# A change to a kernel

A Trainium2 kernel in raw Bass. Each change is traced through the code before it is run; then its result is given, and at the end why.

## The inputs

From the reference program:

~~~python
kernel_name = 'mk_flamingo_gated_d2_seqx_r2_d05e49'
~~~

The reference program's inputs, by name, type and shape:

~~~text
x: float32 [2, 2048, 512]
ctx_1024: float32 [2, 77, 512]
mask_BxS2_bf0: bool [2, 77]
g_xattn: float32 [2]
g_ffn: float32 [2]
L0_xattn_W: float32 [512, 512]
L0_xattn_b: float32 [512]
L0_ffn_w_up: float32 [2048, 512]
L0_ffn_w_down: float32 [512, 2048]
L1_xattn_Wq: float32 [512, 512]
L1_xattn_bq: float32 [512]
L1_xattn_Wkv: float32 [512, 1024]
L1_xattn_bkv: float32 [1024]
L1_xattn_Wout: float32 [512, 512]
L1_xattn_bout: float32 [512]
L1_ffn_gate_w: float32 [2048, 512]
L1_ffn_up_w: float32 [2048, 512]
L1_ffn_down_w: float32 [512, 2048]
L1_ffn_s_in: float32 [1]
L1_ffn_s_in_down: float32 [1]
~~~

## The kernel

This version passes the check below. Parts that the changes do not touch are left out, as marked.

~~~python
import numpy as np
import concourse.bass as bass
from concourse import mybir
from contextlib import ExitStack
F32, F16, BF16, F8 = mybir.dt.float32, mybir.dt.float16, mybir.dt.bfloat16, mybir.dt.float8e4
U8, U16, U32 = mybir.dt.uint8, mybir.dt.uint16, mybir.dt.uint32
ALU = mybir.AluOpType
ACT = mybir.ActivationFunctionType
AX = mybir.AxisListType
P = 128
B, S, D = 2, 2048, 512
M = 77
F = 2048
KD = D // P
KF = F // P
TILES = 4
T = TILES * P
GROUPS = B * S // T
HEADS, HD = 16, 32
HC = P // HD
NC = HEADS // HC
BLOCK = 16
PIECES = F * D // (P * F)
LN_EPS, RMS_EPS = 1e-5, 1e-8
FP4_MAX, FP8_MAX = 6.0, 448.0
SHRINK = 2.0 ** -14
ROUND8 = 1.5 * 2.0 ** 20
FP4_PIECES = [(n, i) for n in range(3) for i in range(PIECES)]
QUANT_PARTS = 5
# ... lines 30 to 33 left out
UP_AT = {NORM2_AT + 3: 0, NORM2_AT + 4: 1, NORM2_AT + 5: 2}
VAR4_AT = TILES * NC + 3
X4_STEPS = {VAR4_AT + 2: (0, 1), VAR4_AT + 3: (2,), VAR4_AT + 4: (3,), VAR4_AT + 5: (4,)}
STEPS = max(TILES * NC + 10, NORM2_AT + 6)
CHUNKS = F // D
UP_SLOTS = TILES * CHUNKS
SLOT_DOWN = 2 * CHUNKS
SLOT_MS = {UP_SLOTS // 2 + 2: 0, UP_SLOTS + 2: 1}
# ... lines 42 to 46 left out
TILE_AT = (2, 9, 16, 23)
GU_AT = {TILE_AT[t] + n: 4 * t + n for t in range(TILES) for n in range(4)}
QUANT_AT = {TILE_AT[t] + 4 + i: (t, q) for t in range(TILES) for i, q in enumerate(((0, 1, 2), (3, 4)))}
POST_AT = {TILE_AT[t] + (10 if t < TILES - 1 else 7): t for t in range(TILES)}
SLOTS = max([SLOT_Q + NC] + [s + 2 for s in POST_AT]) + 1
TAIL_PARTS = ((0, 1), (2,), (3,), (4,))
PREP_SLOTS = SLOT_NORM3 + 3
PREPS = [(m, q) for m in range(len(FP4_PIECES)) for q in range(2, QUANT_PARTS)]
PREP_AT = {s: PREPS[len(PREPS) * s // PREP_SLOTS:len(PREPS) * (s + 1) // PREP_SLOTS] for s in range(PREP_SLOTS)}
POOL_MS = {UP_SLOTS // 2 + 2: 0, UP_SLOTS: 1}
HT_AFTER = {3: 0, 4: 1, 6: 2, 8: 3}
WT_AT = [16 * (TILES * min(m, 2 * PIECES) + max(m - 2 * PIECES, 0)) for m in range(len(FP4_PIECES) + 1)]
WT_DONE = WT_AT[-1]
RADD = bass.bass_isa.ReduceOp.add
RMAX = bass.bass_isa.ReduceOp.max
def build(nc, x, ctx_t, ctx_n, mask, gates, s_in_r, w0, w0_t, b0_c, w_up_t, w_dn_t, wq, bq_c, wkv, bk_c,
          bv_r, wout, bout_r, gate_w, up_w, down_w, out):
    with ExitStack() as ctx:
        def sb(name, shape, dt):
            return ctx.enter_context(nc.sbuf_tensor(name, shape, dt))
# ... lines 67 to 70 left out
        w_down = sb("w_down", [P, KF, D], BF16)
# ... lines 72 to 84 left out
        powers = sb("powers", [P, 2, TILES], F32)
        def cols(name, n):
            return sb(name, [P, n], F32)
        gate_in, tg = cols("gate_in", 4), cols("tg", 4)
        s_in = cols("s_in", 2)
        bq, bk, b0 = cols("bq", KD), cols("bk", KD), cols("b0", KD)
        b0_two = sb("b0_two", [P, KD, 2], F32)
        wsum, thr, nthr = cols("wsum", 3), cols("thr", 2), cols("nthr", 2)
        wmax, red = cols("wmax", 3), cols("red", 5)
        wgl, wsc, wg = cols("wgl", 3), cols("wsc", 3), cols("wg", 3)
        x_sc, x_g = cols("x_sc", 1), cols("x_g", 1)
        h_sc, h_g = cols("h_sc", 1), cols("h_g", 1)
        inv, half_cg, kap, kd = cols("inv", 4), cols("half_cg", 1), cols("kap", 1), cols("kd", 1)
        xin = sb("xin", [P, TILES, D], F32)
        xb = sb("xb", [P, TILES, D], F32)
        x3 = sb("x3", [P, TILES, D], F32)
        xt = [sb(f"xt{i}", [P, KD, T], F16) for i in range(2)]
        region = sb("region", [P, 2 * KF * T], F16)
        half = KF * T
        def f16_at(at, *dims):
            return region[:, at:at + dims[0] * dims[1]].rearrange("p (a b) -> p a b", a=dims[0])
        hn = [f16_at(i * 2 * F, 2, F) for i in range(2)]
# ... lines 107 to 109 left out
        def f32_at(at, n):
            return region[:, at:at + 2 * n].bitcast(F32)
# ... lines 112 to 138 left out
        hid = sb("hid", [P, F], F32)
        pair = sb("pair", [P, 2, F], F16)
        code_all, hq = pair[:, 0, :], pair[:, 1, :].bitcast(BF16)
        spare = pair[:, :, :].rearrange("p r f -> p (r f)").bitcast(F32)
        xqt = sb("xqt", [P, TILES, KD, P], BF16)
        hqt = sb("hqt", [P, KF, P], BF16)
        th = sb("th", [P, 2, D], F32)
        NB = F // BLOCK
        amax, sc, ex, sr = (cols(n, NB) for n in ("amax", "sc", "ex", "sr"))
        sc_b = sb("sc_b", [P, 2 * NB], BF16)
        flat_down, flat_hqt = (a[:, :, :].rearrange("p a d -> p (a d)") for a in (w_down, hqt))
        xqt_rows = xqt[:, :, :, :].rearrange("p t k c -> p t (k c)")
        NW = PIECES * NB
        kept_w = [a[:, at:at + 2 * NW].bitcast(F32) for a, at in ((flat_down, 0), (flat_down, 2 * NW), (flat_hqt, 0))]
        scale_w = [a[:, at:at + 2 * NW] for a, at in ((flat_down, 4 * NW), (flat_down, 6 * NW), (flat_hqt, 2 * NW))]
        kept = [kept_w[n][:, i * NB:(i + 1) * NB] for n, i in FP4_PIECES]
        scale_b = [scale_w[n][:, 2 * i * NB:2 * (i + 1) * NB] for n, i in FP4_PIECES]
        piece_in = (hid[:, :], x3[:, :, :].rearrange("p t d -> p (t d)"))
        ct = xb[:, 0:2, :].rearrange("p a d -> p (a d)")[:, 0:KD * B * M].rearrange("p (k n) -> p k n", k=KD)
        et = g32[:, :, :].rearrange("p a d -> p (a d)")[:, 0:KD * B * M].rearrange("p (k n) -> p k n", k=KD)
        mask_b = xqt_rows[0:1, 2, :].bitcast(U8)[:, 0:B * M].rearrange("p (b m) -> p b m", b=B)
        w0_s = stage_w[:, 0:2048].rearrange("p (k d) -> p k d", k=KD)
        w0t_s = stage_w[:, 2048:4096].rearrange("p (k d) -> p k d", k=KD)
        wkv_s = stage_w[:, 4096:8192].rearrange("p (k d) -> p k d", k=KD)
        spare_w = spare.rearrange("p (k d) -> p k d", k=KD)
        hid_w = hid[:, :].rearrange("p (k d) -> p k d", k=KD)
        bank = [ctx.enter_context(nc.psum_tensor(f"bank{i}", [P, D], F32)) for i in range(8)]
        names = ("pool_step pool_const dve_step loaded_small loaded_w0 loaded_w0t loaded_b0 loaded_kv loaded_q "
                 "loaded_o loaded_up loaded_dn loaded_piece0 loaded_piece1 split wout_hi wout_lo ctx_psum ctx_done tern_part tern_done wsum_all "
                 "wmax_part wmax_all piece_read piece_codes wt_done tanh_done").split()
        per = dict(xin=32, var1=1, var2=1, var3=1, var4=2, rstd1=1, rstd2=1, rstd3=1, rstd4=2,
                   xn1=4, xn2=4, xn3=4, tr1=4, tr2=4, tr3=4, xh1=4, xh2=4, xh3=4, xl1=4, xl2=4, xl3=4,
                   sc1=4, nm1=4, ex1=4, p1t=4, p1h=4, p1l=4, o1=4, x1=4,
                   up=16, g32=16, hh=16, hl=16, sq=16, ms=2, rms=2, ht_even=64, ht_odd=64, dn=4, x2=4,
                   qp=4, q32=4, qh=4, ql=4, sc3=16, nm3=16, p3=16, p3t=16, p3h=16,
                   p3l=16, o3=16, on3=4, ott=4, oth=4, otl=4, out3=4, x3=4,
                   xq=2, xqt=32, gu=16, th=16, gate=16, hg=16, hid=16, hq=4, hqt=64, dn4=4,
                   out4=4, stored=32)
        ahead = dict(stored=per["stored"])
        sm = {n: ctx.enter_context(nc.semaphore("p_" + n)) for n in names}
        sg = {n: ctx.enter_context(nc.semaphore("g_" + n)) for n in per}
        def tile_at(n, lag):
            t, c = divmod(n - lag, NC)
            return t if c == NC - 1 and 0 <= t < TILES else None
        def tile1_at(n, lag):
            return START1.index(n - lag) if n - lag in START1 else None
        def want_ht(eng, g, t):
            want(eng, ("ht_even", "ht_odd")[t % 2], g, 32 * (t // 2 + 1))
        def want(eng, name, g, k=None):
            eng.wait_ge(sg[name], g * per[name] + (per[name] if k is None else k) + ahead.get(name, 0))
        x_g_ap = x.rearrange("b (g t p) d -> g b p t d", t=TILES // B, p=P)
        out_g_ap = out.rearrange("b (g t p) d -> g b p t d", t=TILES // B, p=P)
        block = ctx.enter_context(nc.Block())
        @block.sync
        def _(sp):
            def load(dst, src, name):
                sp.dma_start(dst, src).then_inc(sm[name], 16)
            def load_x(g):
                for b in range(B):
                    sp.dma_start(xin[:, 2 * b:2 * b + 2, :], x_g_ap[g, b]).then_inc(sg["xin"], 16)
            def chunks(w, k):
                return w.rearrange("(k p) d -> p k d", k=k)
            def load_piece(dst, n, i, m):
                name = f"loaded_piece{m % 2}"
                w = (gate_w, up_w, down_w)[n]
                if n < 2:
                    load(dst.rearrange("p (c d) -> p c d", c=TILES),
                         w.rearrange("(c p) d -> p c d", p=P)[:, TILES * i:TILES * (i + 1), :], name)
                else:
                    load(dst, w[i * P:(i + 1) * P, :], name)
# ... lines 209 to 229 left out
            for m, (n, i) in enumerate(FP4_PIECES):
                if m < 2:
                    sp.wait_ge(sm["ctx_done"], 2)
                else:
                    sp.wait_ge(sm["wmax_part"], m - 1)
                load_piece(piece_in[m % 2], n, i, m)
            def turn(m):
                n, i = FP4_PIECES[m]
                sp.wait_ge(sm["piece_codes"], m + 1)
                if n == 2:
                    sp.dma_start_transpose(w_down[:, :, i * P:(i + 1) * P], hq[:, :]).then_inc(sm["wt_done"], 16)
                else:
                    for t in range(TILES):
                        c = TILES * i + t
                        sp.dma_start_transpose((w_gate, w_gup)[n][:, :, c * P:(c + 1) * P],
                                               hq[:, t * D:(t + 1) * D]).then_inc(sm["wt_done"], 16)
            def turn_ht(g, t):
                done = ("ht_even", "ht_odd")[t % 2]
                for i, made in enumerate(("hh", "hl")):
                    want(sp, made, g, CHUNKS * (t + 1))
                    if t >= 2 and i == 0:
                        want(sp, "dn", g, t - 1)
                    sp.dma_start_transpose(ht[i][:, t % 2], hn[i][:, t % 2]).then_inc(sg[done], 16)
            for m, (n, i) in enumerate(FP4_PIECES):
                if m < 2:
                    sp.wait_ge(sm["wmax_part"], len(FP4_PIECES) - 1 + m)
                else:
                    sp.wait_ge(sm["piece_read"], m - 1)
                load_piece(piece_in[m % 2], n, i, m)
                if m >= 2:
# ... lines 260 to 266 left out
            def turn_x(g, h):
                want(sp, "xq", g, h + 1)
                if h:
                    want(sp, "xqt", g, 16)
                sp.dma_start_transpose(xqt[:, 2 * h:2 * h + 2].rearrange("p t k c -> p (t k) c"),
                                       hq[:, 2 * h * D:2 * (h + 1) * D]).then_inc(sg["xqt"], 16)
            def turn_h(g, t):
                want(sp, "hq", g, t + 1)
                if t:
                    want(sp, "dn4", g, t)
                sp.dma_start_transpose(hqt[:, :, :], hq[:, :]).then_inc(sg["hqt"], 16)
            def store(g, b):
                want(sp, "out4", g, 2 * b + 2)
                sp.dma_start(out_g_ap[g, b], x3[:, 2 * b:2 * b + 2, :]).then_inc(sg["stored"], 16)
            def turns(g, g1, g2):
                for h in range(2):
                    turn_x(g, h)
                if g1 is not None:
                    turn_ht(g1, 0)
                    turn_ht(g1, 1)
                turn_h(g, 0)
                if g1 is not None:
                    turn_ht(g1, 2)
                    turn_ht(g1, 3)
                turn_h(g, 1)
                store(g, 0)
                turn_h(g, 2)
                if g2 is not None:
                    want(sp, "x2", g1)
                    load_x(g2)
                turn_h(g, 3)
                store(g, 1)
            for g in range(GROUPS - 2):
                turns(g, g + 1, g + 2)
            turns(GROUPS - 2, GROUPS - 1, None)
            turns(GROUPS - 1, None, None)
            want(sp, "stored", GROUPS - 1)
        @block.gpsimd
        def _(pool):
            eng = nc.gpsimd
# ... lines 307 to 321 left out
            def root(stage, g):
                want(pool, f"var{stage}", g)
                eng.tensor_tensor(rstd[:, 0, :], ve[:, 0, :], powers[:, 0, :], ALU.pow).then_inc(sg[f"rstd{stage}"], 1)
            def root4(g, a):
                want(pool, "var4", g, a + 1)
                eng.tensor_tensor(rstd[:, 1, 2 * a:2 * a + 2], ve[:, 1, 2 * a:2 * a + 2], powers[:, 0, 0:2],
                                  ALU.pow).then_inc(sg["rstd4"], 1)
            def phase_a(g3, g1):
                if g1 is not None:
                    want(pool, "var2", g1)
                    eng.tensor_tensor(sdev[:, :, :], ve2[:, :, :], powers[:, :, :], ALU.pow).then_inc(sg["rstd2"], 1)
                if g3 is not None:
                    root4(g3, 0)
            def phase_b(g, s4, g1):
                if s4 is not None:
                    root4(s4, 1)
                for s in range(UP_SLOTS):
                    t, n = divmod(s, CHUNKS)
                    ns = slice(n * D, (n + 1) * D)
                    want(pool, "hh", g, s + 1)
                    if t >= 2 and n == 0:
                        want_ht(pool, g, t - 2)
                    eng.tensor_tensor(hn[1][:, t % 2, ns], g32[:, s % 2, :], hn[0][:, t % 2, ns],
                                      ALU.subtract).then_inc(sg["hl"], 1)
                    if s + 1 in POOL_MS:
                        a = POOL_MS[s + 1]
                        want(pool, "ms", g, a + 1)
                        ts = slice(2 * a, 2 * a + 2)
                        eng.tensor_tensor(rms[:, ts], ms[:, ts], powers[:, 1, ts], ALU.pow).then_inc(sg["rms"], 1)
                root(3, g)
                if g1 is not None:
                    root(1, g1)
# ... lines 354 to 367 left out
        def _(act):
            eng = nc.scalar
            act.wait_ge(sm["loaded_small"], 4 * 16)
            eng.activation(tg[:, :], gate_in[:, :], ACT.Tanh).then_inc(sm["tanh_done"], 1)
            act.wait_ge(sm["loaded_o"], 16)
            eng.activation(w_o[0][:, :, :], spare_w, ACT.Copy).then_inc(sm["wout_hi"], 1)
            dump = w_down[:, :, :].rearrange("p k d -> p (k d)")
            act.wait_ge(sm["loaded_dn"], 2 * 16)
            for i in range(2):
                eng.activation(dump[:, i * F * KD // 2:(i + 1) * F * KD // 2], stage_dn[i], ACT.Abs,
                               accum_out=wsum[:, 1 + i:2 + i]).then_inc(sm["tern_part"], 1)
            act.wait_ge(sm["loaded_up"], 16)
            act.wait_ge(sm["tern_part"], 2)
            eng.activation(dump, stage_w, ACT.Abs, accum_out=wsum[:, 0:1]).then_inc(sm["tern_part"], 1)
            def x_hi(stage, g, t):
                want(act, f"tr{stage}", g, t + 1)
                eng.activation(xt[0][:, :, t * P:(t + 1) * P],
                               bank[t % 2][:, :].rearrange("p (k t) -> p k t", k=KD),
                               ACT.Copy).then_inc(sg[f"xh{stage}"], 1)
            def stage1(g, n):
                if (u := tile1_at(n, 1)) is not None:
                    x_hi(1, g, u)
                if (u := tile1_at(n, 3)) is not None:
                    want(act, "nm1", g, u + 1)
                    eng.activation(p1[:, u % 2, :], bank[u % 2][:, 0:M], ACT.Exp, bias=nm1[:, u:u + 1],
                                   accum_out=rs1[:, u:u + 1]).then_inc(sg["ex1"], 1)
                if (u := tile1_at(n, 4)) is not None:
                    want(act, "p1t", g, u + 1)
                    eng.activation(pt1[0][:, u % 2, :], bank[u % 2][0:M, P:2 * P], ACT.Copy).then_inc(sg["p1h"], 1)
                for t in T2_AT.get(n - 1, ()):
                    x_hi(2, g, t)
            def up(g, s):
                t, n = divmod(s, CHUNKS)
                want(act, "up", g, s + 1)
                if s >= 2:
                    want(act, "hl", g, s - 1)
                eng.activation(g32[:, s % 2, :], bank[s % 2][:, :], ACT.Gelu).then_inc(sg["g32"], 1)
                if t >= 2 and n == 0:
                    want_ht(act, g, t - 2)
                eng.activation(hn[0][:, t % 2, n * D:(n + 1) * D], bank[s % 2][:, :], ACT.Gelu).then_inc(sg["hh"], 1)
                want(act, "g32", g, s + 1)
                eng.activation(sq[:, :], g32[:, s % 2, :], ACT.Square,
                               accum_out=ssq[:, t, n:n + 1]).then_inc(sg["sq"], 1)
            def tanh4(g, u):
                want(act, "gate", g, u + 1)
                if u >= 2:
                    want(act, "hid", g, u - 1)
                eng.activation(th[:, u % 2, :], bank[4][:, :], ACT.Tanh, scale=half_cg[:, :]).then_inc(sg["th"], 1)
            def query(g, c):
                want(act, "qp", g, c + 1)
                if c >= 2:
                    want(act, "ql", g, c - 1)
                eng.activation(q32[:, c % 2, :], bank[2 + c % 2][:, :], ACT.Identity,
                               bias=bq[:, c:c + 1]).then_inc(sg["q32"], 1)
                eng.activation(qt[0][:, c, :], bank[2 + c % 2][:, :], ACT.Identity,
                               bias=bq[:, c:c + 1]).then_inc(sg["qh"], 1)
            def attend(g, n):
                if 2 <= n <= TILES * NC + 1:
# ... lines 426 to 431 left out
                if n < TILES * NC:
# ... lines 433 to 436 left out
                    for j in range(HC):
                        h = HC * c + j
                        last = eng.activation(p3[:, n % 2, j, :], bank[4 + n % 2][:, j * M:(j + 1) * M], ACT.Exp,
                                              bias=nm3[:, n % 2, j:j + 1], accum_out=rs3[:, t % 2, h:h + 1])
                    last.then_inc(sg["p3"], 1)
                t = tile_at(n, 6)
                if t is not None:
# ... lines 444 to 446 left out
                    eng.activation(ot[0], bank[3][:, :].rearrange("p (k t) -> p k t", k=KD),
                                   ACT.Copy).then_inc(sg["oth"], 1)
            def phase_a(g3, g1):
                for n in range(STEPS):
                    if g1 is not None:
                        stage1(g1, n)
                    if g3 is not None:
                        attend(g3, n)
            def phase_b(g, s4):
                for s in range(SLOTS):
                    if s < UP_SLOTS:
                        up(g, s)
                    if s == SLOT_T3:
                        for t in range(TILES):
                            x_hi(3, g, t)
                    if SLOT_Q <= s < SLOT_Q + NC:
                        query(g, s - SLOT_Q)
                    if s4 is not None and s in GU_AT:
                        tanh4(s4, GU_AT[s])
            phase_a(None, 0)
            phase_b(0, None)
            for g in range(GROUPS - 2):
                phase_a(g, g + 1)
                phase_b(g + 1, g)
            g = GROUPS - 1
            phase_a(g - 1, g)
            phase_b(g, g - 1)
            phase_a(g, None)
            for u in range(4 * TILES):
                tanh4(g, u)
        @block.vector
        def _(dve):
            eng = nc.vector
            steps = [0]
            def done(ins):
                steps[0] += 1
                ins.then_inc(sm["dve_step"], 1)
            def settle():
                dve.wait_ge(sm["dve_step"], steps[0])
            def split(hi, lo, src):
                done(eng.tensor_copy(hi, src))
                settle()
                done(eng.tensor_tensor(lo, src, hi, ALU.subtract))
# ... lines 490 to 502 left out
            settle()
            eng.memset(th[0:1, 0, 0:1], 0.0).then_inc(sm["ctx_done"], 1)
            dve.wait_ge(sm["ctx_psum"], 2)
            for c in range(KD):
# ... lines 507 to 515 left out
            settle()
            eng.tensor_tensor(w_q[1][:, :, :], hid_w, w_q[0][:, :, :], ALU.subtract).then_inc(sm["split"], 1)
            dve.wait_ge(sm["loaded_kv"], 5 * 16)
            dve.wait_ge(sm["tanh_done"], 1)
            for b in range(B):
                done(eng.tensor_scalar(sq[0:M, :], x3[0:M, b, :], tg[0:M, 0:1], None, ALU.mult))
# ... lines 522 to 567 left out
            def tile_stats(stage, g, src, t):
                done(eng.bn_stats(stats[:, 1 if stage == 4 else 0, t, :], src[:, t, :]))
            def norm_stats(stage, g, tiles=range(TILES)):
                s = 1 if stage == 4 else 0
                ts = slice(tiles[0], tiles[-1] + 1)
                settle()
                for t in tiles:
                    done(eng.bn_aggr(mv[:, s, t, :], stats[:, s, t, :]))
                settle()
                dst = ve2[:, 0, ts] if stage == 2 else ve[:, s, ts]
                if stage == 2:
                    done(eng.tensor_copy(ve2[:, 1, :], mv[:, 0, :, 1]))
                    settle()
                eng.tensor_scalar(dst, mv[:, s, ts, 1], LN_EPS, None, ALU.add).then_inc(sg[f"var{stage}"], 1)
# ... lines 582 to 598 left out
            def x_lo(stage, g, t):
                want(dve, f"xh{stage}", g, t + 1)
                sl = slice(t * P, (t + 1) * P)
                eng.tensor_tensor(xt[1][:, :, sl], bank[t % 2][:, :].rearrange("p (k t) -> p k t", k=KD),
                                  xt[0][:, :, sl], ALU.subtract).then_inc(sg[f"xl{stage}"], 1)
            def norm1(g):
                want(dve, "xin", g)
                for t in range(TILES):
                    tile_stats(1, g, xin, t)
                norm_stats(1, g)
                norm(1, g, xin)
# ... lines 610 to 635 left out
            def mean_square(g, a):
                ts = slice(2 * a, 2 * a + 2)
                want(dve, "sq", g, UP_SLOTS // 2 * (a + 1))
                done(eng.tensor_reduce(ms[:, ts], ssq[:, ts, :], AX.X, ALU.add))
                settle()
                eng.tensor_scalar(ms[:, ts], ms[:, ts], 1.0 / F, None, ALU.mult).then_inc(sg["ms"], 1)
            def root_scale(g, a):
                ts = slice(2 * a, 2 * a + 2)
                want(dve, "rms", g, a + 1)
                done(eng.tensor_scalar(rr2[:, ts], rms[:, ts], RMS_EPS, None, ALU.add))
                settle()
                done(eng.reciprocal(rr2[:, ts], rr2[:, ts]))
                settle()
                done(eng.tensor_scalar(rr2[:, ts], rr2[:, ts], tg[:, 2:3], None, ALU.mult))
                settle()
            def down2(g, t):
                want(dve, "dn", g, t + 1)
                eng.scalar_tensor_tensor(xb[:, t, :], bank[2 + t % 2][:, :], rr2[:, t:t + 1], xin[:, t, :],
                                         ALU.mult, ALU.add).then_inc(sg["x2"], 1)
# ... lines 655 to 674 left out
            def quantise(src, scale, gain, parts, last, piece=None, tiles=range(TILES)):
                nt = len(tiles)
                bs, fs = (slice(tiles[0] * n, (tiles[0] + nt) * n) for n in (NB // 4, D))
                peaks, sc_, ex_, sr_ = (a[:, bs] for a in (amax, sc, ex, sr))
                sc_b_ = sc_b[:, 2 * bs.start:2 * bs.stop]
                if piece is not None:
                    sr_, sc_b_ = kept[piece], scale_b[piece]
                code, hq_ = code_all[:, fs], hq[:, fs]
                tops = src.bitcast(BF16).rearrange("p (n two) -> p n two", two=2)[:, :, 1]
                blocks = src.rearrange("p (b j) -> p b j", j=BLOCK)
                nb = NB // 4 * nt
                if 0 in parts:
                    done(eng.tensor_reduce(peaks, blocks, AX.X, ALU.max, apply_absolute_value=True))
                if 1 in parts:
                    block_scales(peaks, sc_, ex_, sr_, sc_b_, scale, gain)
                if 2 in parts:
                    settle()
                    done(eng.tensor_tensor(blocks, blocks, sr_.unsqueeze(2).to_broadcast([P, nb, BLOCK]), ALU.mult))
                if 3 in parts:
                    settle()
                    top = FP4_MAX * SHRINK
                    ins = eng.tensor_scalar(code, tops, top, -top, ALU.min, ALU.max)
                    if piece is not None:
                        ins.then_inc(sm["piece_read"], 1)
                        dve.wait_ge(sm["piece_read"], piece + 1)
                    else:
                        done(ins)
                        settle()
                    done(eng.tensor_scalar(code.bitcast(U16), code.bitcast(U16), 0.5, 2.0 ** -9, ALU.add, ALU.mult))
                    settle()
                    done(eng.tensor_scalar(code.bitcast(U16), code.bitcast(U16), 2.0 ** 9, None, ALU.mult))
                if 4 in parts:
                    settle()
                    pairs, hq_pairs = (a.rearrange("p (b i two) -> p b i two", i=BLOCK // 2, two=2) for a in (code, hq_))
                    wide = sc_b_.rearrange("p (b two) -> p b two", two=2).unsqueeze(2).to_broadcast([P, nb, BLOCK // 2, 2])
                    eng.tensor_tensor(hq_pairs, pairs, wide, ALU.mult).then_inc(last, 1)
            def x4(g, a):
                want(dve, "rstd4", g, a + 1)
                for t in (2 * a, 2 * a + 1):
                    done(eng.tensor_scalar(xb[:, t, :], x3[:, t, :], mv[:, 1, t, 0:1], rstd[:, 1, t:t + 1],
                                           ALU.subtract, ALU.mult))
                settle()
            def quant_x4(g, a, parts):
                src = xb[:, 2 * a:2 * a + 2, :].rearrange("p t d -> p (t d)")
                quantise(src, x_sc[:, :], x_g[:, :], parts, sg["xq"], tiles=(2 * a, 2 * a + 1))
            def hidden(g, u, buf=hid):
                n = u % 4
                want(dve, "th", g, u + 1)
                eng.scalar_tensor_tensor(th[:, u % 2, :], th[:, u % 2, :], 1.0, bank[4][:, :], ALU.add,
                                         ALU.mult).then_inc(sg["hg"], 1)
                want(dve, "hg", g, u + 1)
                want(dve, "gu", g, u + 1)
                eng.tensor_tensor(buf[:, n * D:(n + 1) * D], th[:, u % 2, :], bank[5][:, :], ALU.mult).then_inc(sg["hid"], 1)
            def quant4(g, t, parts, buf=hid):
                want(dve, "hid", g, 4 * t + 4)
                if QUANT_PARTS - 1 in parts:
                    if t:
                        want(dve, "hqt", g, 16 * t)
                    else:
                        want(dve, "xqt", g)
                quantise(buf[:, :], h_sc[:, :], h_g[:, :], parts, sg["hq"])
            def out4(g, t):
                want(dve, "dn4", g, t + 1)
                eng.scalar_tensor_tensor(x3[:, t, :], bank[7][:, :], kd[:, :], x3[:, t, :], ALU.mult,
                                         ALU.add).then_inc(sg["out4"], 1)
            def prepare(m, q):
                n, i = FP4_PIECES[m]
                if q == PREPS[0][1]:
                    if i == 0:
                        block_scales(kept_w[n], th[:, 0, :], th[:, 1, :], kept_w[n], scale_w[n],
                                     wsc[:, n:n + 1], wg[:, n:n + 1])
                    j = len(FP4_PIECES) + m
                    dve.wait_ge(sm[f"loaded_piece{m % 2}"], 16 * (j // 2 + 1))
                if q == QUANT_PARTS - 1 and m:
                    dve.wait_ge(sm["wt_done"], WT_AT[m])
                quantise(piece_in[m % 2], None, None, [q], sm["piece_codes"], m)
            def attend(g, n):
# ... lines 752 to 794 left out
            def phase_a(g3, g1):
                for n in range(STEPS):
                    if g3 is not None:
                        attend(g3, n)
                    if g1 is not None:
                        stage1(g1, n)
            def phase_b(g, s4, g1):
                if s4 is not None:
                    norm_stats(4, s4, (2, 3))
                for s in range(SLOTS):
                    if s in SLOT_MS:
                        mean_square(g, SLOT_MS[s])
                    if s - 1 in SLOT_MS:
                        root_scale(g, SLOT_MS[s - 1])
                    if s in SLOT_DOWN2:
                        t = SLOT_DOWN2.index(s)
                        down2(g, t)
                        want(dve, "x2", g, t + 1)
                        tile_stats(3, g, xb, t)
                        if t == TILES - 1:
                            norm_stats(3, g)
                    if s == SLOT_NORM3:
                        norm(3, g, xb)
                    if s == SLOT_T3:
                        for t in range(TILES):
                            x_lo(3, g, t)
                    if SLOT_Q < s <= SLOT_Q + NC:
                        c = s - SLOT_Q - 1
                        want(dve, "qh", g, c + 1)
                        eng.tensor_tensor(qt[1][:, c, :], q32[:, c % 2, :], qt[0][:, c, :],
                                          ALU.subtract).then_inc(sg["ql"], 1)
                    if s == SLOT_NORM1 and g1 is not None:
                        norm1(g1)
                    if s4 is None:
                        for m, q in PREP_AT.get(s, []):
                            prepare(m, q)
                    else:
                        if s in X4_AT:
                            if 0 in X4_AT[s]:
                                x4(s4, 1)
                            quant_x4(s4, 1, X4_AT[s])
                        if s in GU_AT:
                            hidden(s4, GU_AT[s])
                        if s in QUANT_AT:
                            t, q = QUANT_AT[s]
                            quant4(s4, t, q)
                        if s - 2 in POST_AT:
                            out4(s4, POST_AT[s - 2])
            def block_maxima(m):
                n, i = FP4_PIECES[m]
                dve.wait_ge(sm[f"loaded_piece{m % 2}"], 16 * (m // 2 + 1))
                eng.tensor_reduce(kept[m], piece_in[m % 2].rearrange("p (b j) -> p b j", j=BLOCK),
                                  AX.X, ALU.max, apply_absolute_value=True).then_inc(sm["wmax_part"], 1)
            norm1(0)
            for n in range(STEPS):
                stage1(0, n)
                if n % 2 == 0 and n // 2 < len(FP4_PIECES):
                    block_maxima(n // 2)
            dve.wait_ge(sm["wmax_part"], len(FP4_PIECES))
            for n in range(3):
                eng.tensor_reduce(wmax[:, n:n + 1], kept_w[n], AX.X, ALU.max).then_inc(sm["wmax_all"], 1)
            dve.wait_ge(sm["wsum_all"], 3)
            def scalar(out, a, b, op, c=None, op1=None):
                done(eng.tensor_scalar(out, a, b, c, op, op1) if op1 is not None else eng.tensor_scalar(out, a, b, None, op))
                settle()
# ... lines 860 to 862 left out
            scalar(wsc[:, :], wgl[:, :], 1 / FP4_MAX, ALU.mult)
            scalar(wg[:, :], wgl[:, :], SHRINK, ALU.mult)
            scalar(x_sc[:, :], s_in[:, 0:1], 1 / FP4_MAX, ALU.mult)
            scalar(x_g[:, :], s_in[:, 0:1], SHRINK, ALU.mult)
            scalar(inv[:, 0:2], wgl[:, 0:2], s_in[:, 0:1], ALU.mult)
            scalar(inv[:, 2:3], wgl[:, 2:3], s_in[:, 1:2], ALU.mult)
            done(eng.reciprocal(inv[:, 0:3], inv[:, 0:3]))
            settle()
            scalar(half_cg[:, :], inv[:, 0:1], 0.5, ALU.mult)
            scalar(kap[:, :], half_cg[:, :], inv[:, 1:2], ALU.mult)
            scalar(kap[:, :], kap[:, :], s_in[:, 1:2], ALU.mult)
            scalar(h_sc[:, :], kap[:, :], 1 / FP4_MAX, ALU.mult)
            scalar(h_g[:, :], kap[:, :], SHRINK, ALU.mult)
            scalar(kd[:, :], inv[:, 2:3], tg[:, 3:4], ALU.mult)
            phase_b(0, None, 1)
            dve.wait_ge(sm["piece_read"], len(FP4_PIECES))
            dve.wait_ge(sm["wt_done"], WT_DONE)
            for g in range(GROUPS - 2):
                phase_a(g, g + 1)
                phase_b(g + 1, g, g + 2)
            g = GROUPS - 1
            phase_a(g - 1, g)
            phase_b(g, g - 1, None)
            phase_a(g, None)
            norm_stats(4, g, (2, 3))
            x4(g, 1)
            bufs = (hid, xin[:, :, :].rearrange("p t d -> p (t d)"))
            for t in range(TILES):
                for n in range(4):
                    hidden(g, 4 * t + n, bufs[t % 2])
                    if t:
                        quant4(g, t - 1, TAIL_PARTS[n], bufs[(t - 1) % 2])
                    else:
                        quant_x4(g, 1, TAIL_PARTS[n])
                    if t > 1 and n == 2:
                        out4(g, t - 2)
            quant4(g, TILES - 1, range(QUANT_PARTS), bufs[(TILES - 1) % 2])
            for t in (TILES - 2, TILES - 1):
                out4(g, t)
        @block.tensor
        def _(pe):
            mm, tr = nc.tensor.matmul, nc.tensor.transpose
            def product(out, pairs):
                for n, (lhs, rhs) in enumerate(pairs):
                    last = mm(out, lhs, rhs, start=(n == 0), stop=(n == len(pairs) - 1))
                return last
            pe.wait_ge(sm["loaded_w0t"], 2 * 16)
            for c in range(KD):
                cs = slice(c * P, (c + 1) * P)
                last = product(bank[6 + c // 2][:, 256 * (c % 2):256 * (c % 2) + B * M],
                               [(w0t_s[:, k, cs], ct[:, k, :]) for k in range(KD)])
            last.then_inc(sm["ctx_psum"], 1)
            pe.wait_ge(sm["loaded_w0"], 16)
            pe.wait_ge(sm["ctx_done"], 1)
# ... lines 917 to 925 left out
            for b in range(B):
                last = product(bank[4 + b][0:M, :],
                               [(ct[:, k, b * M:(b + 1) * M], wkv_s[:, k, D:2 * D]) for k in range(KD)])
            last.then_inc(sm["ctx_psum"], 1)
            pe.wait_ge(sm["tern_done"], 3)
            def x_t(stage, g, t):
                want(pe, f"xn{stage}", g, t + 1)
                if t >= 2:
                    want(pe, *(("x1", g, t - 1) if stage == 1 else (f"xl{stage}", g, t - 1)))
                elif stage == 2:
                    want(pe, "x1", g, t + 3)
                elif stage == 3:
                    want(pe, "hh", g)
                for k in range(KD):
                    last = tr(bank[t % 2][:, k * P:(k + 1) * P], xn[:, t, k * P:(k + 1) * P], ident[:, :])
                last.then_inc(sg[f"tr{stage}"], 1)
            def stage1(g, n):
                if (u := tile1_at(n, 2)) is not None:
# ... lines 944 to 966 left out
            def up(g, s):
                t, n = divmod(s, CHUNKS)
                if s < 2:
                    want(pe, "xl2", g)
                else:
                    want(pe, "hh", g, s - 1)
                ts = slice(t * P, (t + 1) * P)
                product(bank[s % 2][:, :], [(xt[i][:, k, ts], w_up[:, k, n * D:(n + 1) * D]) for k in range(KD)
                                            for i in range(2)]).then_inc(sg["up"], 1)
            def down(g, t, q, first):
# ... lines 977 to 984 left out
                        last = mm(bank[2 + t % 2][:, :], ht[i][:, t % 2, f, :], w_dn[:, f, :],
                                  start=(f == 0 and i == 0), stop=(f == KF - 1 and i == 1))
                if q == 3:
                    last.then_inc(sg["dn"], 1)
            def gate_up(g, u):
                t, n = divmod(u, 4)
                ns = slice(n * D, (n + 1) * D)
                for i, (w, read) in enumerate(((w_gate, "hg"), (w_gup, "hid"))):
                    if u:
                        want(pe, read, g, u)
                    if n == 0 and t % 2 == 0 and i == 0:
                        want(pe, "xqt", g, 16 * (t // 2 + 1))
                    if u == 0 and i == 0:
                        want(pe, "p3", g)
                    last = product(bank[4 + i][:, :], [(xqt[:, t, k, :], w[:, k, ns]) for k in range(KD)])
                    last.then_inc(sg["gate" if i == 0 else "gu"], 1)
            def down4(g, t):
                want(pe, *(("out4", g, t) if t else ("p3l", g)))
                want(pe, "hqt", g, 16 * (t + 1))
                product(bank[7][:, :], [(hqt[:, k, :], w_down[:, k, :]) for k in range(KF)]).then_inc(sg["dn4"], 1)
            def query(g, c):
                if c >= 2:
                    want(pe, "qh", g, c - 1)
                else:
                    want(pe, "x2", g, c + 3)
                cs = slice(c * P, (c + 1) * P)
                product(bank[2 + c % 2][:, :],
                        [pr for k in range(KD) for pr in ((w_q[0][:, k, cs], xt[0][:, k, :]),
                                                          (w_q[0][:, k, cs], xt[1][:, k, :]),
                                                          (w_q[1][:, k, cs], xt[0][:, k, :]))]).then_inc(sg["qp"], 1)
            def attend(g, n):
# ... lines 1016 to 1027 left out
                if 4 <= n <= TILES * NC + 3:
# ... lines 1029 to 1034 left out
                    for j in range(HC):
                        h = HC * c + j
                        es = slice(h * HD, (h + 1) * HD)
                        last = product(bank[2][:, es], [(pt3[0][0:M, m % 2, j, :], vals1[0][:, b, es]),
                                                        (pt3[0][0:M, m % 2, j, :], vals1[1][:, b, es]),
                                                        (pt3[1][0:M, m % 2, j, :], vals1[0][:, b, es])])
                    last.then_inc(sg["o3"], 1)
                if 2 <= n <= TILES * NC + 1:
                    m = n - 2
# ... lines 1044 to 1058 left out
                if t is not None:
                    want(pe, "otl", g, t + 1)
                    product(bank[3][:, :],
# ... lines 1062 to 1064 left out
                            + [(row_one[:, :], borow[:, :])]).then_inc(sg["out3"], 1)
            def phase_a(g3, g1):
                for n in range(STEPS):
                    if g3 is not None:
                        attend(g3, n)
                    if g1 is not None:
                        stage1(g1, n)
            def phase_b(g, s4):
                for s in range(SLOTS):
                    if s < UP_SLOTS and s not in UP_AT.values():
                        up(g, s)
                    if SLOT_DOWN <= s < SLOT_DOWN + 4 * TILES:
                        down(g, *divmod(s - SLOT_DOWN, 4), s4 is None)
                    if s == SLOT_T3:
                        for t in range(TILES):
                            x_t(3, g, t)
                    if SLOT_Q <= s < SLOT_Q + NC:
                        if s == SLOT_Q:
                            want(pe, "xl3", g)
                        query(g, s - SLOT_Q)
                    if s4 is not None:
                        if s in GU_AT:
                            gate_up(s4, GU_AT[s])
                        if s - 1 in POST_AT:
                            down4(s4, POST_AT[s - 1])
            phase_a(None, 0)
            phase_b(0, None)
            pe.wait_ge(sm["piece_codes"], len(FP4_PIECES))
            pe.wait_ge(sm["wt_done"], WT_DONE)
            for g in range(GROUPS - 2):
                phase_a(g, g + 1)
                phase_b(g + 1, g)
            g = GROUPS - 1
            phase_a(g - 1, g)
            phase_b(g, g - 1)
            phase_a(g, None)
            for u in range(4 * TILES):
                gate_up(g, u)
                if u >= 2 * 4 and u % 4 == 1:
                    down4(g, u // 4 - 2)
            for t in (TILES - 2, TILES - 1):
                down4(g, t)
def kernel(x, ctx_1024, mask_BxS2_bf0, g_xattn, g_ffn, L0_xattn_W, L0_xattn_b, L0_ffn_w_up, L0_ffn_w_down,
           L1_xattn_Wq, L1_xattn_bq, L1_xattn_Wkv, L1_xattn_bkv, L1_xattn_Wout, L1_xattn_bout,
           L1_ffn_gate_w, L1_ffn_up_w, L1_ffn_down_w, L1_ffn_s_in, L1_ffn_s_in_down):
    import concourse.bacc as bacc
    from concourse.bass_utils import run_bass_kernel_spmd
    def rows(a, n):
        return np.broadcast_to(a, (n,) + a.shape)
    def by_chunk(a):
        return a.reshape(KD, P).T
    ctx_1024 = np.asarray(ctx_1024)
    bkv = np.asarray(L1_xattn_bkv)
    arrays = dict(
        x=x, ctx_t=ctx_1024.transpose(2, 0, 1), ctx_n=ctx_1024.transpose(1, 0, 2),
        mask=np.asarray(mask_BxS2_bf0)[None],
        gates=rows(np.concatenate([np.asarray(g_xattn), np.asarray(g_ffn)]), P),
        s_in_r=rows(np.concatenate([np.asarray(L1_ffn_s_in), np.asarray(L1_ffn_s_in_down)]), P),
        w0=L0_xattn_W, w0_t=np.asarray(L0_xattn_W).T, b0_c=by_chunk(np.asarray(L0_xattn_b)),
        w_up_t=np.asarray(L0_ffn_w_up).T, w_dn_t=np.asarray(L0_ffn_w_down).T,
        wq=L1_xattn_Wq, bq_c=by_chunk(np.asarray(L1_xattn_bq)),
        wkv=L1_xattn_Wkv, bk_c=by_chunk(bkv[:D]), bv_r=rows(bkv[D:], M),
        wout=L1_xattn_Wout, bout_r=rows(np.asarray(L1_xattn_bout), 2),
        gate_w=L1_ffn_gate_w, up_w=L1_ffn_up_w, down_w=L1_ffn_down_w)
    nc = bacc.Bacc("TRN2", target_bir_lowering=False, num_devices=1)
    ins, args = {}, {}
    for name, a in arrays.items():
        a = np.ascontiguousarray(a)
        ins[f"in_{name}"] = a
        args[name] = nc.dram_tensor(f"in_{name}", a.shape, mybir.dt.from_np(a.dtype), kind="ExternalInput").ap()
    out = nc.dram_tensor("out_x", (B, S, D), F32, kind="ExternalOutput").ap()
    build(nc, **args, out=out)
    return run_bass_kernel_spmd(nc, [ins], core_ids=[0]).results[0]["out_x"]
~~~

## The check

Each version is built for the chip and then run in the instruction-level simulator with its race detector on. The run must end, and the outputs must be finite and agree with the reference within bounds. A version can fail by a data race, a semaphore race, a deadlock, NaN or inf, wrong values, a read of memory that it has not written, or a refusal by the build. The simulator fills memory that was never written with NaN and refuses most reads of bytes that still belong to an earlier tile.

## Change 1, to the kernel above

~~~diff
--- before.py
+++ after.py
@@ -92,9 +92,8 @@
         wsum, thr, nthr = cols("wsum", 3), cols("thr", 2), cols("nthr", 2)
         wmax, red = cols("wmax", 3), cols("red", 5)
         wgl, wsc, wg = cols("wgl", 3), cols("wsc", 3), cols("wg", 3)
-        x_sc, x_g = cols("x_sc", 1), cols("x_g", 1)
-        h_sc, h_g = cols("h_sc", 1), cols("h_g", 1)
-        inv, half_cg, kap, kd = cols("inv", 4), cols("half_cg", 1), cols("kap", 1), cols("kd", 1)
+        inv, each = cols("inv", 4), cols("each", 11)
+        x_sc, x_g, h_sc, h_g, half_cg, kap, kd, cg, kap_s, hs_sc, hs_g = (each[:, i:i + 1] for i in range(11))
         xin = sb("xin", [P, TILES, D], F32)
         xb = sb("xb", [P, TILES, D], F32)
         x3 = sb("x3", [P, TILES, D], F32)
@@ -147,6 +146,7 @@
         amax, sc, ex, sr = (cols(n, NB) for n in ("amax", "sc", "ex", "sr"))
         sc_b = sb("sc_b", [P, 2 * NB], BF16)
         flat_down, flat_hqt = (a[:, :, :].rearrange("p a d -> p (a d)") for a in (w_down, hqt))
+        last_t = xqt[:, :, :, :].rearrange("p t k c -> p (t k) c")
         xqt_rows = xqt[:, :, :, :].rearrange("p t k c -> p t (k c)")
         NW = PIECES * NB
         kept_w = [a[:, at:at + 2 * NW].bitcast(F32) for a, at in ((flat_down, 0), (flat_down, 2 * NW), (flat_hqt, 0))]
@@ -275,6 +275,11 @@
                 if t:
                     want(sp, "dn4", g, t)
                 sp.dma_start_transpose(hqt[:, :, :], hq[:, :]).then_inc(sg["hqt"], 16)
+            def turn_last(g, a):
+                want(sp, "hq", g, TILES + a)
+                want(sp, "gu", g)
+                sp.dma_start_transpose(last_t[:, a * KF // 2:(a + 1) * KF // 2, :],
+                                       hq[:, 2 * a * D:2 * (a + 1) * D]).then_inc(sg["hqt"], 16)
             def store(g, b):
                 want(sp, "out4", g, 2 * b + 2)
                 sp.dma_start(out_g_ap[g, b], x3[:, 2 * b:2 * b + 2, :]).then_inc(sg["stored"], 16)
@@ -294,7 +299,11 @@
                 if g2 is not None:
                     want(sp, "x2", g1)
                     load_x(g2)
-                turn_h(g, 3)
+                if g1 is not None:
+                    turn_h(g, 3)
+                else:
+                    for a in range(2):
+                        turn_last(g, a)
                 store(g, 1)
             for g in range(GROUPS - 2):
                 turns(g, g + 1, g + 2)
@@ -413,6 +422,11 @@
                 if u >= 2:
                     want(act, "hid", g, u - 1)
                 eng.activation(th[:, u % 2, :], bank[4][:, :], ACT.Tanh, scale=half_cg[:, :]).then_inc(sg["th"], 1)
+            def silu4(g, u):
+                want(act, "gate", g, u + 1)
+                if u >= 2:
+                    want(act, "hid", g, u - 1)
+                eng.activation(th[:, u % 2, :], bank[4][:, :], ACT.Silu, scale=cg[:, :]).then_inc(sg["th"], 1)
             def query(g, c):
                 want(act, "qp", g, c + 1)
                 if c >= 2:
@@ -473,7 +487,7 @@
             phase_b(g, g - 1)
             phase_a(g, None)
             for u in range(4 * TILES):
-                tanh4(g, u)
+                silu4(g, u)
         @block.vector
         def _(dve):
             eng = nc.vector
@@ -723,6 +737,11 @@
                 eng.scalar_tensor_tensor(th[:, u % 2, :], th[:, u % 2, :], 1.0, bank[4][:, :], ALU.add,
                                          ALU.mult).then_inc(sg["hg"], 1)
                 want(dve, "hg", g, u + 1)
+                want(dve, "gu", g, u + 1)
+                eng.tensor_tensor(buf[:, n * D:(n + 1) * D], th[:, u % 2, :], bank[5][:, :], ALU.mult).then_inc(sg["hid"], 1)
+            def hidden_last(g, u, buf):
+                n = u % 4
+                want(dve, "th", g, u + 1)
                 want(dve, "gu", g, u + 1)
                 eng.tensor_tensor(buf[:, n * D:(n + 1) * D], th[:, u % 2, :], bank[5][:, :], ALU.mult).then_inc(sg["hid"], 1)
             def quant4(g, t, parts, buf=hid):
@@ -869,6 +888,10 @@
             done(eng.reciprocal(inv[:, 0:3], inv[:, 0:3]))
             settle()
             scalar(half_cg[:, :], inv[:, 0:1], 0.5, ALU.mult)
+            scalar(cg[:, :], inv[:, 0:1], 1.0, ALU.mult)
+            scalar(kap_s[:, :], inv[:, 1:2], s_in[:, 1:2], ALU.mult)
+            scalar(hs_sc[:, :], kap_s[:, :], 1 / FP4_MAX, ALU.mult)
+            scalar(hs_g[:, :], kap_s[:, :], SHRINK, ALU.mult)
             scalar(kap[:, :], half_cg[:, :], inv[:, 1:2], ALU.mult)
             scalar(kap[:, :], kap[:, :], s_in[:, 1:2], ALU.mult)
             scalar(h_sc[:, :], kap[:, :], 1 / FP4_MAX, ALU.mult)
@@ -887,16 +910,32 @@
             norm_stats(4, g, (2, 3))
             x4(g, 1)
             bufs = (hid, xin[:, :, :].rearrange("p t d -> p (t d)"))
+            def quant_tail(t, parts):
+                want(dve, "hid", g, 4 * t + 4)
+                if QUANT_PARTS - 1 in parts:
+                    if t:
+                        want(dve, "hqt", g, 16 * t)
+                    else:
+                        want(dve, "xqt", g)
+                quantise(bufs[t % 2], hs_sc[:, :], hs_g[:, :], parts, sg["hq"])
+            def quant_last(a, parts):
+                want(dve, "hid", g, 4 * TILES - 2 + 2 * a)
+                if QUANT_PARTS - 1 in parts:
+                    want(dve, "hqt", g, 16 * (TILES - 1))
+                quantise(bufs[1][:, 2 * a * D:2 * (a + 1) * D], hs_sc[:, :], hs_g[:, :], parts, sg["hq"],
+                         tiles=(2 * a, 2 * a + 1))
             for t in range(TILES):
                 for n in range(4):
-                    hidden(g, 4 * t + n, bufs[t % 2])
+                    hidden_last(g, 4 * t + n, bufs[t % 2])
                     if t:
-                        quant4(g, t - 1, TAIL_PARTS[n], bufs[(t - 1) % 2])
+                        quant_tail(t - 1, TAIL_PARTS[n])
                     else:
                         quant_x4(g, 1, TAIL_PARTS[n])
                     if t > 1 and n == 2:
                         out4(g, t - 2)
-            quant4(g, TILES - 1, range(QUANT_PARTS), bufs[(TILES - 1) % 2])
+            quant_last(0, range(QUANT_PARTS - 1))
+            quant_last(0, (QUANT_PARTS - 1,))
+            quant_last(1, range(QUANT_PARTS))
             for t in (TILES - 2, TILES - 1):
                 out4(g, t)
         @block.tensor
@@ -991,7 +1030,7 @@
                 ns = slice(n * D, (n + 1) * D)
                 for i, (w, read) in enumerate(((w_gate, "hg"), (w_gup, "hid"))):
                     if u:
-                        want(pe, read, g, u)
+                        want(pe, "th" if read == "hg" and g == GROUPS - 1 else read, g, u)
                     if n == 0 and t % 2 == 0 and i == 0:
                         want(pe, "xqt", g, 16 * (t // 2 + 1))
                     if u == 0 and i == 0:
@@ -1102,8 +1141,13 @@
                 gate_up(g, u)
                 if u >= 2 * 4 and u % 4 == 1:
                     down4(g, u // 4 - 2)
-            for t in (TILES - 2, TILES - 1):
-                down4(g, t)
+            down4(g, TILES - 2)
+            want(pe, "out4", g, TILES - 1)
+            for k in range(KF):
+                if k in (0, KF // 2):
+                    want(pe, "hqt", g, 16 * (TILES if k == 0 else TILES + 1))
+                last = mm(bank[7][:, :], last_t[:, k, :], w_down[:, k, :], start=(k == 0), stop=(k == KF - 1))
+            last.then_inc(sg["dn4"], 1)
 def kernel(x, ctx_1024, mask_BxS2_bf0, g_xattn, g_ffn, L0_xattn_W, L0_xattn_b, L0_ffn_w_up, L0_ffn_w_down,
            L1_xattn_Wq, L1_xattn_bq, L1_xattn_Wkv, L1_xattn_bkv, L1_xattn_Wout, L1_xattn_bout,
            L1_ffn_gate_w, L1_ffn_up_w, L1_ffn_down_w, L1_ffn_s_in, L1_ffn_s_in_down):
~~~

### Trace

1. The diff in order, without judgement:
 - Seven [P,1] tensors become columns of `each` [P,11] F32, with new `cg, kap_s, hs_sc, hs_g`.
 - `last_t` is a view of `xqt` as [P, 16, 128].
 - `turn_last` (SP) transposes halves of `hq` into `last_t` and increments `hqt`. It replaces `turn_h(g, 3)` when g1 is None.
 - `silu4` (ACT) replaces `tanh4` in the tail, writing `th`.
 - `hidden_last` (DVE) drops the `hg` operation.
 - New scalars are computed in the setup chain.
 - `quant_tail` and `quant_last` (DVE) work on `bufs`, `hq` and semaphore `hq`.
 - The PE's `gate_up` waits on `th` instead of `hg` in the last group.
 - The last down product reads `last_t` in two halves, waiting on `hqt`, into bank 7.

2. Columns. `range(11)` matches eleven names and `cols("each", 11)`. Seven 4-byte tensors become 44 bytes, a raw growth of 16 bytes per partition; the full SBUF total cannot be formed. Each name is a [P,1] slice, and a further `[:, :]` on it keeps that shape. `inv[:, 0:3]` is reciprocated and settled before `cg` and `kap_s` read it, and every `scalar` call settles. `hs_sc` and `hs_g` follow `kap_s`. All are written before `phase_b(0, None, 1)`. ACT reads `cg` only after gate 0 of group 7, which depends on later DVE work through `xq` and `xqt`. This closes.

3. Does the algebra agree? Before, hidden = (tanh(cg·g/2)+1)·g·u, with kap = (cg/2)·inv1·s. Now th = silu(cg·g) = (cg·g/2)(tanh(cg·g/2)+1), so the factor cg/2 is already inside and kap_s = inv1·s. The products match. The `hs_*` scales use the same 1/6 and SHRINK. Silu is an activation the Trainium skill lists, with a [P,1] scale and PSUM input allowed.

4. Tail handshakes on bank 4 and `th`. At u=0 there is no read wait. At u=1 the PE waits `th` ≥ 7·16+1, so silu 0 has read bank 4, and `hidden_last` no longer reads that bank. At u=15 it waits for count 15. Bank 5 keeps `hid`. `silu4` at u=2 waits for `hid` 1 before rewriting slot 0 of `th`; at u=15 it waits for 14. `hg` gets no increments in group 7, and the only place that would wait for them is the replaced one. `g == GROUPS - 1` with GROUPS=8 is true only in the tail loop. No cycle appears here.

5. `hq` counts in group 7 (base 28): `quant_tail(0..2)` gives 1, 2, 3. `quant_last(0,(4,))` gives 4 and `quant_last(1)` gives 5. `turn_last` waits for TILES+a = 4, then 5. The count passes per=4, but no later group exists to be confused by it.

6. DVE data. `quant_last(0)` waits for `hid` 14, so u=12 and 13 have written `bufs[1][:, 0:1024]`; a=1 waits for 16. `tiles=(0,1)` gives blocks 0:64 and columns 0:1024; `(2,3)` gives 64:128 and 1024:2048. Each src has 1024 columns, which is 64 blocks of 16, matching nb = 32·2. Before writing `hq`, a wait for `hqt` 48 covers the transposes of t=0..2. The second half of `hq` may be written while the first is being transposed, but the bytes are disjoint. `block_scales` is left out, so its inner steps are not judged; its slices are disjoint per half.

7. `last_t` destination. a=0 writes chunks 0:8 and a=1 writes 8:16, each from 1024 source columns = 8 blocks of 128. `want(sp, "gu", g)` waits for all 16 up products, after the last read of `xqt` (matmuls complete in order, and gate 15 precedes up 15). Overwriting `xqt` is safe. Chunk k holds hidden columns 128k, matching `w_down[:, k, :]`.

8. Is there a cycle? SP reaches `turn_last(0)` after `turn_h(2)`, which needs `dn4` 2. The PE issues `down4(0)` at u=9 and `down4(1)` at u=13, then finishes gate_up 15 without needing `turn_last`. `down4(2)` waits for `out4` 2 and `hqt` 48. DVE issues `out4(1)` at t=3, n=2, and `out4(2)` after the `quant_last` calls, which need only `hqt` 48. The last product waits for `out4` 3. Everything can advance.

9. The `hqt` waits. Base is 7·64 = 448. `turn_h(0..2)` bring it to 496. `turn_last(0)` adds 16 (512) and `turn_last(1)` adds 16 (528). The PE waits for `16 * TILES` → 512 before k=0, and for 528 before k=8. Can the second transpose be in flight with the first? Between them SP has only `want(sp, "hq", g, 5)` and a `gu` wait already met. `hq` 5 comes from DVE's `quant_last(1)`, whose waits are `hid` 16 and `hqt` 48, not 64. PE's consumption of the first half feeds nothing that SP waits for in between. So no completion of transpose 0 precedes the issue of transpose 1.

10. Does queue order help? The Trainium skill's DMA page says completion is not FIFO per issuing engine, and warns that two in-flight DMAs sharing a semaphore can fill each other's count. The value 512 can thus be reached with some increments of the a=1 transfer while part of the a=0 transfer is outstanding; the PE would then read chunks 0:8 early.

11. Comparison with the older uses. `turn_x` has `if h: want(sp, "xqt", g, 16)` precisely between its two DMAs, since `gate_up` waits for 16 and then 32. `turn_h` has `want(sp, "dn4", g, t)`, and dn4 t follows the PE's `hqt` wait. In `turn_ht`, both parts of one tile share a semaphore, but the printed `want_ht` waits for the full 32, and even and odd tiles use separate semaphores. `turn_last` alone has an intermediate-count wait with neither guard. The final wait for 528 is sound, since it needs every increment; the wait for 512 is not.

12. Weighing. Values, shapes, bank use and progress all close. The open fault is the PE's wait for `hqt` at 512, which increments of either `turn_last` transfer can meet. The unordered read of `last_t[:, 0:8]` is a consequence of the same wait. The forecast is that the race detector reports this as a semaphore race; the remaining chance is that the timing or the detector's queue model treats the two SP transposes as ordered.

Verdict before the run: it fails with a semaphore race (chance of passing: 14 in 100).

### Result

The version failed with a semaphore race.

~~~text
SemaphoreRace: PE (I-18065) waits for semaphore $193 g_hqt >= 512, which can be met by SP (I-493) (incremented it to 512) and also by SP (I-496) (incremented it to 528): on hardware the wait may pass after either.
~~~

## Trying a fix

Steps 9 to 11 found this fault. I-493 is the `turn_last` transpose for `a` = 0, I-496 the one for `a` = 1, and 512 the PE's wait before `k` = 0. The second issue must follow the first's full count, as in `turn_x`.

~~~diff
--- before.py
+++ after.py
@@ -279,4 +279,6 @@
                 want(sp, "hq", g, TILES + a)
                 want(sp, "gu", g)
+                if a:
+                    want(sp, "hqt", g, 16 * TILES)
                 sp.dma_start_transpose(last_t[:, a * KF // 2:(a + 1) * KF // 2, :],
                                        hq[:, 2 * a * D:2 * (a + 1) * D]).then_inc(sg["hqt"], 16)
~~~

SP now issues the second transpose only after `hqt` reaches 512, so its increments cannot meet the PE's wait for 512. The new wait counts only transposes that SP has already issued, so it adds no deadlock, and the final count stays 528. It needs no space. The remaining risk is a fault hidden behind the first: a data race on `hq` or `xqt`, or values from `ACT.Silu`. The printed waits and algebra make either unlikely. Chance of passing: 90 in 100.

The patched version passed the check.

The run confirms that making SP wait for `hqt` at 512 before the second `turn_last` transpose removes the race, and that no fault hidden behind it fails this check; the patched version was not run on a chip. It cures the fault. It gives up the overlap of the two transposes, which one semaphore per half would keep. The final wait for 528 needs every increment, so it needs no mending.

## Why change 1 failed

The Trainium skill's DMA page gives the rule: each engine of a transfer adds its own +1, so two DMAs in flight on one semaphore can fill each other's count. Before the change each tile had one transpose, and the `dn4` wait in `turn_h` held back the next until the PE had passed its `hqt` wait.

A chip can be harmed: by that page the matmuls may read `last_t[:, 0:8]` before the first transpose has fully landed. How often is not run.

The trace in hindsight. The forecast before the first run was right. Step 9 decided it, with the missing wait between the two transposes; step 10 gave the rule. Step 4 says of `hg` that "the only place that would wait for them is the replaced one", which holds for group 7 in the printed code: the mid-kernel `hidden` also has `want(dve, "hg", g, u + 1)`, but it is never called for the last group, so nothing hangs. The result settles the doubt in step 12 whether the detector would treat two SP transposes as ordered: it does not. Step 6 left the inside of `block_scales` unjudged. The patched version's pass supports the steps that closed on values and progress.

To carry over. When one DMA is split into two on a shared semaphore and a consumer waits for the intermediate count, check that the second is issued only after something that proves the first complete; otherwise give each its own semaphore or let the consumer wait for the full count of both.
